# Activation-function warm-ups on the scalar engine, with a small operand tile and a semaphore to support them

A Trainium2 kernel in raw Bass, reviewed for correctness before it was run.

## The reference

~~~python
import numpy as np
import jax
import jax.numpy as jnp
def _softmax(x, axis=-1):
    return jax.nn.softmax(x, axis=axis)
def _gelu(x):
    return jax.nn.gelu(x, approximate=True)
def _silu(x):
    return jax.nn.silu(x)
def _sigmoid(x):
    return jax.nn.sigmoid(x)
def _layernorm(x, axis=-1, eps=1e-05):
    m = jnp.mean(x, axis=axis, keepdims=True)
    v = jnp.var(x, axis=axis, keepdims=True)
    return (x - m) / jnp.sqrt(v + eps)
def _scatter_add(tgt, idx, src, axis=0):
    return tgt.at[idx].add(src)
def _segment_sum(src, seg, n):
    return jax.ops.segment_sum(src, seg, n)
kernel_name = 'mk_metaformer_d2_conv_nhwc768_r4_4c4161'
def setup_inputs(seed: int=0):
    np.random.seed(seed)
    _w = jnp.asarray
    def _rec_inputs():
        import jax
        import jax.numpy as jnp
        _gk = jax.random.key(seed)
        x = -0.0002221 + 1 * jax.random.normal(jax.random.fold_in(_gk, 1), (8, 16, 16, 192), jnp.float32)
        return x
    x = _rec_inputs()
    def _L0_conv_setup():
        import jax, jax.numpy as jnp
        import numpy as np
        WS = 14
        NH = 12
        DIM = 192
        key = jax.random.key(seed)
        ks = jax.random.split(key, 6)
        hd = DIM // NH
        return {'x': jax.random.normal(ks[0], (8, 16, 16, DIM), jnp.float32), 'qkv_w': jax.random.normal(ks[1], (3 * DIM, DIM), jnp.float32) * 0.02, 'qkv_b': jnp.zeros((3 * DIM,), jnp.float32), 'proj_w': jax.random.normal(ks[2], (DIM, DIM), jnp.float32) * 0.02, 'proj_b': jnp.zeros((DIM,), jnp.float32), 'rel_pos_h': jax.random.normal(ks[3], (2 * WS - 1, hd), jnp.float32) * 0.02, 'rel_pos_w': jax.random.normal(ks[4], (2 * WS - 1, hd), jnp.float32) * 0.02}
    _L0_conv_all = _L0_conv_setup()
    _L0_conv_in = {k: v for k, v in _L0_conv_all.items() if k in ('qkv_w', 'qkv_b', 'proj_w', 'proj_b', 'rel_pos_h', 'rel_pos_w')}
    del _L0_conv_all
    def _L0_ffn_setup():
        import jax, jax.numpy as jnp
        import numpy as np
        B, S, D_IN, D_HID, D_OUT = (32, 128, 192, 768, 192)
        key = jax.random.key(seed)
        k1, k2, k3, k4 = jax.random.split(key, 4)
        init_k = float(np.sqrt(1.0 / D_IN))
        init_k2 = float(np.sqrt(1.0 / D_HID))
        x = jax.random.normal(k1, (B, S, D_IN), dtype=jnp.float32)
        in_weight = jax.random.uniform(k2, (D_HID, D_IN), dtype=jnp.float32, minval=-init_k, maxval=init_k)
        in_bias = jax.random.uniform(k3, (D_HID,), dtype=jnp.float32, minval=-init_k, maxval=init_k)
        out_weight = jax.random.uniform(k4, (D_HID, D_OUT), dtype=jnp.float32, minval=-init_k2, maxval=init_k2)
        return {'x': x, 'in_weight': in_weight, 'in_bias': in_bias, 'out_weight': out_weight}
    _L0_ffn_all = _L0_ffn_setup()
    _L0_ffn_in = {k: v for k, v in _L0_ffn_all.items() if k in ('in_weight', 'in_bias', 'out_weight')}
    del _L0_ffn_all
    def _L1_conv_setup():
        import jax, jax.numpy as jnp
        import numpy as np
        B, H, W, C = (16, 32, 16, 192)
        NB = 4
        BS = C // NB
        SCALE = 0.02
        def _crandn(key, shape):
            kr, ki = jax.random.split(key)
            return (SCALE * jax.random.normal(kr, shape) + 1j * SCALE * jax.random.normal(ki, shape)).astype(jnp.complex64)
        def _crelu(z):
            return jax.lax.complex(jax.nn.relu(z.real), jax.nn.relu(z.imag))
        key = jax.random.key(seed)
        ks = jax.random.split(key, 8)
        x = jax.random.normal(ks[0], (B, H, W, C), dtype=jnp.float32)
        w1 = _crandn(ks[1], (NB, BS, BS))
        b1 = _crandn(ks[2], (NB, BS))
        w2 = _crandn(ks[3], (NB, BS, BS))
        b2 = _crandn(ks[4], (NB, BS))
        lim = 1.0 / np.sqrt(C)
        Wb = jax.random.uniform(ks[5], (C, C), minval=-lim, maxval=lim, dtype=jnp.float32)
        bb = jax.random.uniform(ks[6], (C,), minval=-lim, maxval=lim, dtype=jnp.float32)
        return {'x': x, 'w1': w1, 'b1': b1, 'w2': w2, 'b2': b2, 'Wb': Wb, 'bb': bb}
    _L1_conv_all = _L1_conv_setup()
    _L1_conv_in = {k: v for k, v in _L1_conv_all.items() if k in ('w1', 'b1', 'w2', 'b2', 'Wb', 'bb')}
    del _L1_conv_all
    def _L1_ffn_setup():
        import jax, jax.numpy as jnp
        import numpy as np
        TOP_K = 2
        key = jax.random.key(seed)
        ks = jax.random.split(key, 5)
        B, S, D, H, E = (1, 512, 192, 768, 8)
        x = jax.random.normal(ks[0], (B, S, D), dtype=jnp.float32)
        gate_w = jax.random.normal(ks[1], (E, D), dtype=jnp.float32) * 0.02
        w1 = jax.random.normal(ks[2], (E, D, H), dtype=jnp.float32) * 0.02
        b1 = jnp.zeros((E, H), dtype=jnp.float32)
        w2 = jax.random.normal(ks[3], (E, H, D), dtype=jnp.float32) * 0.02
        b2 = jnp.zeros((E, D), dtype=jnp.float32)
        return {'x': x, 'gate_w': gate_w, 'w1': w1, 'b1': b1, 'w2': w2, 'b2': b2}
    _L1_ffn_all = _L1_ffn_setup()
    _L1_ffn_in = {k: v for k, v in _L1_ffn_all.items() if k in ('gate_w', 'w1', 'b1', 'w2', 'b2')}
    del _L1_ffn_all
    return {'x': x, 'L0_conv_qkv_w': _L0_conv_in['qkv_w'], 'L0_conv_qkv_b': _L0_conv_in['qkv_b'], 'L0_conv_proj_w': _L0_conv_in['proj_w'], 'L0_conv_proj_b': _L0_conv_in['proj_b'], 'L0_conv_rel_pos_h': _L0_conv_in['rel_pos_h'], 'L0_conv_rel_pos_w': _L0_conv_in['rel_pos_w'], 'L0_ffn_in_weight': _L0_ffn_in['in_weight'], 'L0_ffn_in_bias': _L0_ffn_in['in_bias'], 'L0_ffn_out_weight': _L0_ffn_in['out_weight'], 'L1_conv_w1': _L1_conv_in['w1'], 'L1_conv_b1': _L1_conv_in['b1'], 'L1_conv_w2': _L1_conv_in['w2'], 'L1_conv_b2': _L1_conv_in['b2'], 'L1_conv_Wb': _L1_conv_in['Wb'], 'L1_conv_bb': _L1_conv_in['bb'], 'L1_ffn_gate_w': _L1_ffn_in['gate_w'], 'L1_ffn_w1': _L1_ffn_in['w1'], 'L1_ffn_b1': _L1_ffn_in['b1'], 'L1_ffn_w2': _L1_ffn_in['w2'], 'L1_ffn_b2': _L1_ffn_in['b2']}
def reference(x, L0_conv_qkv_w, L0_conv_qkv_b, L0_conv_proj_w, L0_conv_proj_b, L0_conv_rel_pos_h, L0_conv_rel_pos_w, L0_ffn_in_weight, L0_ffn_in_bias, L0_ffn_out_weight, L1_conv_w1, L1_conv_b1, L1_conv_w2, L1_conv_b2, L1_conv_Wb, L1_conv_bb, L1_ffn_gate_w, L1_ffn_w1, L1_ffn_b1, L1_ffn_w2, L1_ffn_b2):
    import jax
    import jax.numpy as jnp
    def _L0_conv_ref(x, qkv_w, qkv_b, proj_w, proj_b, rel_pos_h, rel_pos_w):
        import jax, jax.numpy as jnp
        import numpy as np
        WS = 14
        NH = 12
        DIM = 192
        B, H, W, C = x.shape
        ws, nh = (WS, NH)
        hd = C // nh
        scale = hd ** (-0.5)
        pad_h = -H % ws
        pad_w = -W % ws
        xp = jnp.pad(x, ((0, 0), (0, pad_h), (0, pad_w), (0, 0)))
        Hp, Wp = (H + pad_h, W + pad_w)
        nwh, nww = (Hp // ws, Wp // ws)
        win = xp.reshape(B, nwh, ws, nww, ws, C).transpose(0, 1, 3, 2, 4, 5)
        win = win.reshape(B * nwh * nww, ws, ws, C)
        Bw = win.shape[0]
        N = ws * ws
        qkv = win.reshape(Bw, N, C) @ qkv_w.T + qkv_b
        qkv = qkv.reshape(Bw, N, 3, nh, hd).transpose(2, 0, 3, 1, 4)
        qkv = qkv.reshape(3, Bw * nh, N, hd)
        q, k, v = (qkv[0], qkv[1], qkv[2])
        attn = jnp.einsum('bnd,bmd->bnm', q * scale, k)
        coords = jnp.arange(ws)[:, None] - jnp.arange(ws)[None, :] + (ws - 1)
        Rh = rel_pos_h[coords]
        Rw = rel_pos_w[coords]
        rq = q.reshape(Bw * nh, ws, ws, hd)
        rel_h = jnp.einsum('bhwc,hkc->bhwk', rq, Rh)
        rel_w = jnp.einsum('bhwc,wkc->bhwk', rq, Rw)
        attn = (attn.reshape(-1, ws, ws, ws, ws) + rel_h[:, :, :, :, None] + rel_w[:, :, :, None, :]).reshape(-1, N, N)
        attn = jax.nn.softmax(attn, axis=-1)
        out = (attn @ v).reshape(Bw, nh, ws, ws, hd).transpose(0, 2, 3, 1, 4)
        out = out.reshape(Bw, ws, ws, C)
        out = out @ proj_w.T + proj_b
        xo = out.reshape(B, nwh, nww, ws, ws, C).transpose(0, 1, 3, 2, 4, 5)
        xo = xo.reshape(B, Hp, Wp, C)
        return xo[:, :H, :W, :]
    def _L0_ffn_ref(x, in_weight, in_bias, out_weight):
        import jax, jax.numpy as jnp
        import numpy as np
        B, S, D_IN, D_HID, D_OUT = (32, 128, 192, 768, 192)
        lead = x.shape[:-1]
        xt = x.reshape(-1, in_weight.shape[1])
        h = jax.nn.gelu(jnp.einsum('td,hd->th', xt, in_weight) + in_bias, approximate=False)
        out = jnp.einsum('th,ho->to', h, out_weight)
        return out.reshape(*lead, out_weight.shape[1])
    def _L1_conv_ref(x, w1, b1, w2, b2, Wb, bb):
        import jax, jax.numpy as jnp
        import numpy as np
        B, H, W, C = (16, 32, 16, 192)
        NB = 4
        BS = C // NB
        SCALE = 0.02
        def _crandn(key, shape):
            kr, ki = jax.random.split(key)
            return (SCALE * jax.random.normal(kr, shape) + 1j * SCALE * jax.random.normal(ki, shape)).astype(jnp.complex64)
        def _crelu(z):
            return jax.lax.complex(jax.nn.relu(z.real), jax.nn.relu(z.imag))
        Bsz, Hh, Ww, Cc = x.shape
        nb, bs = (w1.shape[0], w1.shape[1])
        bias = x @ Wb.T + bb
        xb = x.reshape(Bsz, Hh, Ww, nb, bs)
        xf = jnp.fft.rfftn(xb, axes=(1, 2), norm='ortho')
        y = jnp.einsum('bhwnd,ndk->bhwnk', xf, w1) + b1
        y = _crelu(y)
        y = jnp.einsum('bhwnd,ndk->bhwnk', y, w2) + b2
        out = jnp.fft.irfftn(y, s=(Hh, Ww), axes=(1, 2), norm='ortho')
        return out.reshape(Bsz, Hh, Ww, Cc) + bias
    def _L1_ffn_ref(x, gate_w, w1, b1, w2, b2):
        import jax, jax.numpy as jnp
        import numpy as np
        TOP_K = 2
        B, S, D = x.shape
        E, _, H = w1.shape
        T = B * S
        K = TOP_K
        xf = x.reshape(T, D)
        logits = xf @ gate_w.T
        probs = jax.nn.softmax(logits, axis=-1)
        top_w, top_i = jax.lax.top_k(probs, K)
        top_w = top_w / (jnp.sum(top_w, axis=-1, keepdims=True) + 1e-09)
        flat_e = top_i.reshape(-1)
        flat_w = top_w.reshape(-1)
        tok_idx = jnp.repeat(jnp.arange(T), K)
        order = jnp.argsort(flat_e)
        se = flat_e[order]
        pt = tok_idx[order]
        pw = flat_w[order]
        counts = jax.ops.segment_sum(jnp.ones(T * K, jnp.int32), se, num_segments=E)
        starts = jnp.concatenate([jnp.zeros((1,), jnp.int32), jnp.cumsum(counts)[:-1]])
        pos = jnp.arange(T * K) - starts[se]
        cap = T * K
        padded = jnp.zeros((E, cap, D), x.dtype).at[se, pos].set(xf[pt])
        hidden = jax.nn.gelu(jnp.einsum('ecd,edh->ech', padded, w1) + b1[:, None, :], approximate=False)
        out = jnp.einsum('ech,ehd->ecd', hidden, w2) + b2[:, None, :]
        expert_out = out[se, pos] * pw[:, None]
        final = jnp.zeros((T, D), x.dtype).at[pt].add(expert_out)
        return final.reshape(B, S, D)
    def _gn(v, G=32, eps=1e-05):
        B_, H_, W_, C_ = v.shape
        g = v.reshape(B_, H_, W_, G, C_ // G)
        m = jnp.mean(g, axis=(1, 2, 4), keepdims=True)
        s = jnp.var(g, axis=(1, 2, 4), keepdims=True)
        return ((g - m) / jnp.sqrt(s + eps)).reshape(v.shape)
    def _ln_c(v, eps=1e-06):
        m = jnp.mean(v, axis=-1, keepdims=True)
        s = jnp.var(v, axis=-1, keepdims=True)
        return (v - m) / jnp.sqrt(s + eps)
    def _ln_t(v, eps=1e-05):
        m = jnp.mean(v, axis=-1, keepdims=True)
        s = jnp.var(v, axis=-1, keepdims=True)
        return (v - m) / jnp.sqrt(s + eps)
    def _to_tokens(v):
        B_, H_, W_, C_ = v.shape
        return v.reshape(B_, H_ * W_, C_)
    def _from_tokens(t, like):
        return t.reshape(like.shape)
    x = x + _L0_conv_ref(_ln_c(x), L0_conv_qkv_w, L0_conv_qkv_b, L0_conv_proj_w, L0_conv_proj_b, L0_conv_rel_pos_h, L0_conv_rel_pos_w)
    t = _to_tokens(x)
    t = t + _L0_ffn_ref(_ln_t(t), L0_ffn_in_weight, L0_ffn_in_bias, L0_ffn_out_weight)
    x = _from_tokens(t, x)
    x = x + _L1_conv_ref(_ln_c(x), L1_conv_w1, L1_conv_b1, L1_conv_w2, L1_conv_b2, L1_conv_Wb, L1_conv_bb)
    t = _to_tokens(x)
    t = t + _L1_ffn_ref(_ln_t(t), L1_ffn_gate_w, L1_ffn_w1, L1_ffn_b1, L1_ffn_w2, L1_ffn_b2)
    x = _from_tokens(t, x)
    return x
_drawn_inputs = setup_inputs
def setup_inputs(seed=0):
    import zlib
    import numpy as np
    out = dict(_drawn_inputs(seed))
    spreads = {'L0_conv_qkv_b': (0.0, 0.285),
     'L0_conv_proj_b': (0.0, 0.1),
     'L1_ffn_b1': (0.0, 0.437),
     'L1_ffn_b2': (0.0, 0.1)}
    factors = {'L0_conv_qkv_w': 7.385,
     'L0_conv_rel_pos_h': 8.0,
     'L0_conv_rel_pos_w': 8.0,
     'L0_ffn_in_bias': 3.302}
    for name, (base, spread) in spreads.items():
        noise = np.random.default_rng([zlib.crc32(name.encode()), seed]).standard_normal(out[name].shape)
        drawn = base * np.exp(spread * noise) if base else spread * noise
        out[name] = jnp.asarray(drawn.astype(out[name].dtype))
    for name, factor in factors.items():
        out[name] = (out[name] * factor).astype(out[name].dtype)
    return out
~~~

## The kernel before

This version passed the check below.

Parts that the change does not touch are left out, as marked.

~~~python
from contextlib import ExitStack
import concourse.bass as bass
from concourse import mybir
F32 = mybir.dt.float32
BF16 = mybir.dt.bfloat16
I32 = mybir.dt.int32
ALU = mybir.AluOpType
ACT = mybir.ActivationFunctionType
X = mybir.AxisListType.X
ds = bass.ds
P = 128
NIMG = 8
SIDE = 16
TOK = SIDE * SIDE
NTOK = NIMG * TOK
NT = NTOK // P
D = 192
C = 96
WS = 14
WIN = WS * WS
NH = 12
HD = 16
NPAIR = NH // 2
MAINC = WS * SIDE
EDGE = TOK - WIN
PAD0 = P
PAD1 = WIN - PAD0
KBLK = TOK + PAD1
KCOLS = PAD0 + NIMG * KBLK
HALF = 64
KROWS = HALF + 48
AUG = 48
HID = 768
HT = HID // P
FREQ = SIDE * (SIDE // 2 + 1)
FT = FREQ // 2
NE = 8
NTILE = 39
CAP = NTOK + P
FREE = NE * CAP
GROUPS = NT // 4
DX = D + 4
XB = 4
BIG = -1.0e30
MAX_AT = [range(a, b) for a, b in ((0, 2), (2, 4), (4, 6), (6, 9), (9, 13), (13, 17), (17, 20))] + [range(0)] * 3
MAX_BANKS = (0, 1, 7)
LINKS = 31
INVERT_AT = 2
TURN_AT = 7
PRODUCT_AT = {3: 0, 4: 1, 6: 2, 8: 3}
def metaformer(nc, a, out):
    with ExitStack() as ctx:
        def sb(name, shape, dt=F32, stack=ctx):
            return stack.enter_context(nc.sbuf_tensor(name, shape, dt))
        def sem(name):
            return ctx.enter_context(nc.semaphore(name))
        def dram(name, shape, dt=F32):
            return nc.dram_tensor(name, shape, dt, kind="Internal").ap()
        ps = ctx.enter_context(nc.psum_tensor("ps", [P, 8, 512], F32))
        q_d = [dram(f"q_d{k}", (D, NTOK), dt) for k, dt in enumerate((F32, BF16))]
        k_d = [dram(f"k_d{k}", (D, KCOLS), dt) for k, dt in enumerate((F32, BF16))]
        rel_d = [[dram(f"rel{r}_d{k}", (NH * WS, NTOK), dt) for r in "hw"] for k, dt in enumerate((F32, BF16))]
        o_d = dram("o_d", (D, NTOK))
        xs_d = dram("xs_d", (FREE + P, DX))
        x = sb("x", [P, NT, D])
        ident = sb("ident", [P, P])
        stat = sb("stat", [P, NT, 6])
        mv = sb("mv", [P, NT, 2])
        rstd = sb("rstd", [P, NT])
        att = ExitStack()
        v_all = sb("v_all", [P, 2 * NIMG + NIMG + 1, D], stack=att)
        vp = sb("vp", [P, 2, 2 * NIMG + NIMG + 1, 2, 32], stack=att)
        qa = sb("qa", [KROWS, 2, NTOK], stack=att)
        qb = sb("qb", [KROWS, 2, NTOK], BF16, stack=att)
        ka = sb("ka", [KROWS, 2, 2, KCOLS], stack=att)
        kb = sb("kb", [KROWS, 2, 2, KCOLS], BF16, stack=att)
        negm = sb("negm", [P, 2, 32], stack=att)
        nege = sb("nege", [P, 2, 8], stack=att)
        mrow = sb("mrow", [16, 2, WIN], stack=att)
        erow = sb("erow", [8, 2, P], stack=att)
        pre = ExitStack()
        qt = sb("qt", [C, 2, NTOK], stack=pre)
        relh = sb("relh", [C, WS, 84], stack=pre)
        relw = sb("relw", [C, WS, 84], stack=pre)
        lowq = sb("lowq", [C, 2, NTOK], BF16, stack=pre)
        rels = sb("rels", [84, 2, NTOK], stack=pre)
        proj = ExitStack()
        xn1 = sb("xn1", [P, 2, 2, D], stack=proj)
        xt1 = sb("xt1", [C + 1, 2, 2, KBLK], stack=proj)
        pad_x = sb("pad_x", [C + 1, 2, PAD0], stack=proj)
        wqkv = sb("wqkv", [C + 1, 2, 3 * D], stack=proj)
        kst = sb("kst", [C, 2, 2, KBLK], stack=proj)
        kpad = sb("kpad", [C, 2, PAD0], stack=proj)
        lowk = sb("lowk", [C, 2, 2, KBLK], BF16, stack=proj)
        lowp = sb("lowp", [C, 2, PAD0], BF16, stack=proj)
        proj.close()
        lowr = sb("lowr", [84, 2, NTOK], BF16, stack=pre)
        pre.close()
        pt = sb("pt", [98, 8, 2 * WIN], stack=att)
        pte = sb("pte", [P, 2, 2, NIMG * EDGE], stack=att)
        ot = sb("ot", [P, 2, 512], stack=att)
        rsum = sb("rsum", [P, 512], stack=att)
        carry = sb("carry", [1, 1], stack=att)
        att.close()
        def memory(offset, end):
            pos = [offset]
            def place(name, shape, dt=F32):
                t = nc.alloc_sbuf_tensor_at(name, shape, dt, offset=pos[0])
                size = 4
                for n in shape[1:]:
                    size *= n
                pos[0] += -(-size // 32) * 32
                assert pos[0] <= end
                return t
            return place
        w1e = sb("w1e", [C + 1, NE, 2, HID])
        w2e = sb("w2e", [P, NE, HT, D])
        b2e = sb("b2e", [P, NE, D])
        up = memory(181376, 229376)
        ao = up("ao", [C + 1, 2, NTOK])
        wproj = up("wproj", [C + 1, 2, D])
        win = up("win", [C + 1, 2, HID])
        wout = up("wout", [P, HT, D])
        xt = up("xt", [C + 1, 2, 512])
        wb = up("wb", [C + 1, 2, D])
        dft = up("dft", [P, 2, 2 * FREQ])
        idft = up("idft", [FT, 2, 2, TOK])
        aw1 = up("aw1", [C, 2, 3, C])
        aw2 = up("aw2", [C, 2, 2, 2, C])
        ab1 = up("ab1", [C, 2, 2])
        ab2 = up("ab2", [FT, 4 * C])
        down = memory(122048, 181376)
        xn = down("xn", [P, 4, D])
        xf = down("xf", [C, 2, 2, 2, FREQ])
        y1 = down("y1", [C, 2, 2, 2, FREQ])
        y2 = down("y2", [FT, 2, 2, 4 * C])
        ht = down("ht", [P, HT, 512])
        gate = down("gate", [C, 2, NE])
        tri = down("tri", [P, P])
        ones = down("ones", [P, P])
        rev = down("rev", [P, 4, NE])
        step128 = down("step128", [P, NE, 40])
        scan0 = down("scan0", [P, NE, 4])
        first_slot = down("first_slot", [P, NE])
        places = down("places", [P, NT])
        slot_i = [down(f"slot_i{k}", [P, 2, 4], I32) for k in range(2)]
        place_i = down("place_i", [P, 2], I32)
        st4 = down("st4", [P, 4, 6])
        mv4 = down("mv4", [P, 4, 2])
        rstd4 = down("rstd4", [P, 4])
        g = {n: down("g_" + n, [P, 4, NE]) for n in
             ("logit", "sub", "exp", "prob", "eq", "one1", "one2", "rest", "both", "tot", "cum", "slot", "t")}
        v4 = {n: down("v_" + n, [P, 4]) for n in ("max", "sum", "rsum", "m1", "k1", "m2", "k2", "den", "rden",
                                                  "w1", "w2", "s1", "s2")}
        v8 = {n: down("e_" + n, [P, NE]) for n in ("next", "cnt", "padded", "end")}
        next_i = down("next_i", [P, NE], I32)
        above = down("above", [P, NE, 40])
        ended = down("ended", [P, 40, NE])
        tile = {n: down("tile_" + n, [P, 40]) for n in ("ended", "begin", "used", "inside", "slot", "expert", "rev")}
        tile_slot = down("tile_slot_i", [P, 40], I32)
        texp_i = down("texp_i", [P, 40], I32)
        wrow = down("wrow", [P, 2])
        rows = [down(f"rows{k}", [P, 4, DX]) for k in range(2)]
        carry4 = down("carry4", [1, 1])
        xtm = down("xtm", [C, 2, 512])
        xst = down("xst", [C + 1, 2, P])
        over_ht = memory(122048 + 4 * (4 * D + 2 * 4 * 2 * FREQ + 16 * C), 122048 + 34 * 1024)
        xs = over_ht("xs", [P, XB, DX])
        hs = over_ht("hs", [P, HID])
        hts = over_ht("hts", [P, HT, P])
        ys = over_ht("ys", [P, 2, D])
        yb = over_ht("yb", [P, D])
        names = ("x_in0 x_in1 x_in2 x_in3 ident_in rel_in w1_in w2_in w3_in "
                 "stat_ok aggr_ok var_ok sd_ok rstd_ok ones_ok zero_ok "
                 "n1 t1 xt1_ok q1_ps k1_ps v1_ps q1_ok k1_ok v1_ok k1_out0 k1_out1 q1_out kp_out vset "
                 "rel_ps relh_ok relw_ok rel_out0 rel_out1 low_ok k1_low q1_low c_low0 c_low1 "
                 "const_in lb0 lb1 lf0 lf1 v_pair vones "
                 "m_ps m_red m_turned m_row_ok m_in t_ps t_exp pv o_rec o_shuf o_ok o_out o_last0 o_last1 "
                 "ao_in ao_last p_ps res n4 t4 xt4_ok h_ps h_ok f_ps "
                 "a_x a_xf a_p1 a_y1 a_p2 a_y2 a_out moe_in xz "
                 "n_stat n_aggr n_var n_sd n_inv g_n g_t g_xt g_ps gchain g_exp g_both g_col g_rank g_run g_slot g_tab sc "
                 "scattered tchain free_in res_out "
                 "xs_in0 xs_in1 xs_in2 xs_in3 e_t e_xt e_h e_g e_ht e_hts e_y e_yb e_place e_wd e_w e_ys added")
        s = {n: sem(n) for n in names.split()}
        from_one = ("xt1_ok q1_ok k1_ok k1_low v1_ok t1 k1_out0 k1_out1 o_ok t_exp pv o_out res t4 f_ps "
                    "a_x a_y2 a_out scattered e_ys").split()
        block = ctx.enter_context(nc.Block())
        def rel_done(eng, r):
            eng.wait_ge(s[("relh_ok", "relw_ok")[r % 2]], (8, 5)[r % 2] * (r // 2 + 1))
        def keys_stored(eng):
            for k in range(2):
                eng.wait_ge(s[f"k1_out{k}"], 1 + 16 * 4 * (NIMG // 2))
            eng.wait_ge(s["kp_out"], 64)
        def rel_copies(eng, copy, r):
            kind = r % 2
            out_ = rels[:, kind, :].rearrange("p (b t) -> p b t", b=NIMG)
            for j in range(4):
                eng.wait_ge(s["rel_ps"], 4 * r + j + 1)
                bank = ps[0:84, 4 * kind + j, :]
                if kind == 0:
                    rows = bank.rearrange("p (r x) -> p r x", r=4)
                    n = NIMG * WS
                    copy(out_[:, :, 4 * WS * j:4 * WS * (j + 1)].rearrange("p b (r w) -> p r b w", r=4),
                         rows[:, :, 0:n].rearrange("p r (b w) -> p r b w", b=NIMG), "relh_ok")
                    copy(out_[:, :, MAINC + 8 * j:MAINC + 8 * (j + 1)].rearrange("p b (r w) -> p r b w", r=4),
                         rows[:, :, n:P].rearrange("p r (b w) -> p r b w", b=NIMG), "relh_ok")
                else:
                    cols = bank.rearrange("p (r b h) -> p r b h", r=4, b=NIMG)
                    full = out_[:, :, 0:MAINC].rearrange("p b (h w) -> p w b h", w=WS)
                    if j < 3:
                        copy(full[:, 4 * j:4 * j + 4], cols, "relw_ok")
                    else:
                        copy(full[:, 12:14], cols[:, 0:2], "relw_ok")
                        copy(out_[:, :, MAINC:].rearrange("p b (h w) -> p w b h", w=2), cols[:, 2:4], "relw_ok")
        def low_rows(n):
            return (qb[:, n, :], qa[:, n, :]), (kb[:, n, 0, :], ka[:, n, 0, :]), (kb[:, n, 1, :], ka[:, n, 1, :])
        def key_cols(b):
            return PAD0 + b * KBLK
        @block.sync
        def _(sp):
            for name in from_one:
                sp.sem_inc(s[name], 1)
            def tokens(j):
                sp.dma_start(x[:, 4 * j:4 * j + 4, :], a["xp"].rearrange("t p d -> p t d")[:, 4 * j:4 * j + 4, :]
                             ).then_inc(s[f"x_in{j}"], 16)
            tokens(0)
            sp.dma_start(ident[:], a["ident"]).then_inc(s["ident_in"], 16)
            sp.dma_start(wqkv[:], a["wqkv"]).then_inc(s["w1_in"], 16)
            for j in range(1, 4):
                tokens(j)
            sp.dma_start(relh[:], a["relh"]).then_inc(s["rel_in"], 16)
            sp.dma_start(relw[:], a["relw"]).then_inc(s["rel_in"], 16)
            sp.wait_ge(s["zero_ok"], 8)
            for n in range(2):
                for e in range(2):
                    sp.dma_start(qa[e * HALF + 44:e * HALF + 48, n, :], a["qconst"]).then_inc(s["const_in"], 16)
                    sp.dma_start(ka[e * HALF + 16:e * HALF + 48, n, e, :], a["kconst"]).then_inc(s["const_in"], 16)
            sp.dma_start(xs_d[FREE:, :], a["free_rows"]).then_inc(s["free_in"], 16)
            with sp.Fori(0, NIMG // 2) as it:
                for u in range(2):
                    sp.wait_ge(s["k1_low"], 1 + 2 * it + u + 1)
                    for gq in range(2):
                        sp.dma_start(k_d[0][gq * C:(gq + 1) * C, ds(PAD0 + KBLK * u + it * (2 * KBLK), KBLK)],
                                     kst[:, u, gq, :]).then_inc(s[f"k1_out{u}"], 16)
                        sp.dma_start(k_d[1][gq * C:(gq + 1) * C, ds(PAD0 + KBLK * u + it * (2 * KBLK), KBLK)],
                                     lowk[:, u, gq, :]).then_inc(s[f"k1_out{u}"], 16)
            sp.wait_ge(s["q1_ok"], 1 + NIMG)
# ... lines 248 to 263 left out
            def load_pair(p, n, low, queries_keys=True, positions=True):
                Q, K = (qb, kb) if low else (qa, ka)
# ... lines 266 to 304 left out
            for dst, name in ((wproj, "wproj"), (win, "win"), (wout, "wout"), (wb, "wb"), (dft, "dft"), (idft, "idft"),
                              (ab1, "ab1")):
                sp.dma_start(dst[:], a[name]).then_inc(s["w2_in"], 16)
            sp.dma_start(aw1[:, :, 0:2, :], a["aw1"]).then_inc(s["w2_in"], 16)
            sp.dma_start(aw2[:, :, 0, :, :], a["aw2"]).then_inc(s["w2_in"], 16)
            sp.dma_start(aw2[:, :, 1, 1, :], a["aw2"][:, :, 0, :]).then_inc(s["w2_in"], 16)
            sp.dma_start(ab2[:], a["ab2"].broadcast_to([FT, 4 * C])).then_inc(s["w2_in"], 16)
            def pair_step(p, n, more, rows=True):
                if more:
# ... lines 314 to 353 left out
            for e in range(NE):
                sp.dma_start(w1e[:, e, :, :], a["w1e"][:, e, :, :]).then_inc(s["w3_in"], 16)
                sp.dma_start(w2e[:, e, :, :], a["w2e"][:, e, :, :]).then_inc(s["w3_in"], 16)
            sp.dma_start(b2e[:].rearrange("p e d -> p (e d)"), a["b2e"].broadcast_to([P, NE * D])).then_inc(s["w3_in"], 16)
            sp.wait_ge(s["res"], 1 + 3 * NT // 2)
            sp.dma_start(out[0:NT].rearrange("t p d -> p t d"), x[:]).then_inc(s["res_out"], 16)
# ... lines 360 to 381 left out
        def _(pool):
            done = [0]
            def alone(ins):
                ins.then_inc(s["zero_ok"], 1)
                done[0] += 1
                pool.wait_ge(s["zero_ok"], done[0])
            alone(nc.gpsimd.memset(xt1[:], 0.0))
            alone(nc.gpsimd.memset(pad_x[:], 0.0))
            alone(nc.gpsimd.memset(xt1[C:C + 1, :, :, :], 1.0))
            alone(nc.gpsimd.memset(pad_x[C:C + 1, :, :], 1.0))
            alone(nc.gpsimd.memset(vp[:, :, :, :, HD:], 1.0))
            for n in range(2):
                alone(nc.gpsimd.memset(ka[:, n, :, :], 0.0))
            alone(nc.gpsimd.memset(qa[:], 0.0))
            pool.wait_ge(s["const_in"], 16 * 8)
            for k, (dst, src) in enumerate(low_rows(0)):
                nc.gpsimd.tensor_copy(dst, src).then_inc(s["c_low0"], 1)
                pool.wait_ge(s["c_low0"], k + 1)
            def values(p, nbuf):
                for lo, hi, rows in ((0, 2 * NIMG, 98), (2 * NIMG, 3 * NIMG + 1, P)):
                    nc.gpsimd.tensor_copy(
                        vp[0:rows, nbuf, lo:hi, :, 0:HD],
                        v_all[0:rows, lo:hi, ds(p * 32, 32)].rearrange("p k (e d) -> p k e d", e=2)
                    ).then_inc(s["v_pair"], 1)
                    pool.wait_ge(s["v_pair"], p * 2 + (1 if lo == 0 else 2))
            pool.wait_ge(s["v1_ok"], 1 + 2 * NIMG + 1)
            values(0, 0)
            values(1, 1)
            lates = [0]
            def late_op(ins):
                ins.then_inc(s["ones_ok"], 1)
                lates[0] += 1
                pool.wait_ge(s["ones_ok"], lates[0])
            keys_stored(pool)
            pool.wait_ge(s["q1_out"], 64)
            for k in range(2):
                pool.wait_ge(s[f"rel_out{k}"], 64)
            late_op(nc.gpsimd.memset(ao[C:C + 1, :, :], 1.0))
            late_op(nc.gpsimd.memset(xt[C:C + 1, :, :], 1.0))
            pool.wait_ge(s["w2_in"], 16 * 11)
            late_op(nc.gpsimd.tensor_scalar(aw1[:, :, 2, :], aw1[:, :, 1, :], -1.0, None, ALU.mult))
            late_op(nc.gpsimd.tensor_scalar(aw2[:, :, 1, 0, :], aw2[:, :, 0, 1, :], -1.0, None, ALU.mult))
            with pool.Fori(0, NPAIR // 2 - 1) as it:
                for nbuf in range(2):
                    pool.wait_ge(s["pv"], 1 + 10 * it + 5 * nbuf + 5)
                    values(2 * it + 2 + nbuf, nbuf)
            for k in range(2):
                pool.wait_ge(s[f"o_last{k}"], 64)
            nc.gpsimd.memset(ones[:], 1.0).then_inc(s["xz"], 1)
            pool.wait_ge(s["xz"], 1)
            nc.gpsimd.memset(xst[C:C + 1, :, :], 1.0).then_inc(s["xz"], 1)
            for group in range(GROUPS):
                last = group == GROUPS - 1
                pool.wait_ge(s["g_slot"], 2 * group + 2)
                pool.wait_ge(s["g_col"], 4 * group + 4)
                for t in range(4):
                    for k in range(2):
                        nc.gpsimd.indirect_dma_start(
                            xs_d[:, :], bass.IndirectOffsetOnAxis(ap=slot_i[last][:, k, t:t + 1], axis=0),
                            rows[last][:, t, :], None).then_inc(s["sc"], 16)
                pool.wait_ge(s["sc"], 128 * (group + 1))
                pool.sem_inc(s["scattered"], 1)
            pool.wait_ge(s["res_out"], 32)
            acc = out.rearrange("t p d -> (t p) d")
            for j in range(NTILE):
                pool.wait_ge(s["e_ys"], 1 + j + 1)
                if j:
                    pool.wait_ge(s["added"], 16 * j)
                nc.gpsimd.indirect_dma_start(
                    acc, bass.IndirectOffsetOnAxis(ap=place_i[:, j % 2:j % 2 + 1], axis=0), ys[:, j % 2, :], None,
                    compute_op=ALU.add).then_inc(s["added"], 16)
            pool.wait_ge(s["added"], 16 * NTILE)
        @block.scalar
        def _(act):
            def copy(dst, src, done):
                nc.scalar.activation(dst, src, ACT.Copy).then_inc(s[done], 1)
            parts = [0]
            def deviation(lo, hi):
                parts[0] += 1
                act.wait_ge(s["var_ok"], parts[0])
                nc.scalar.activation(rstd[:, lo:hi], rstd[:, lo:hi], ACT.Sqrt).then_inc(s["sd_ok"], 1)
            act.wait_ge(s["zero_ok"], 4)
            deviation(0, 4)
            def turned_image(i, u):
                act.wait_ge(s["t1"], 1 + i + 1)
                copy(xt1[0:C, u, :, 0:TOK], ps[0:C, u, :].rearrange("p (c t) -> p c t", c=2), "xt1_ok")
            def queries(i, u, first):
                act.wait_ge(s["q1_ps"], i + 1)
                copy(qt[:, :, ds(first, TOK)], ps[0:C, 2, :].rearrange("p (g t) -> p g t", g=2), "q1_ok")
            turned_image(0, 0)
            deviation(4, NT)
            with act.Fori(0, NIMG // 2 - 1) as it:
                for u in range(2):
                    turned_image(2 * it + u + 1, 1 - u)
                    queries(2 * it + u, u, u * TOK + it * (2 * TOK))
            turned_image(NIMG - 1, 1)
            act.wait_ge(s["const_in"], 16 * 8)
            low = low_rows(1)
            copy(*low[0], "c_low1")
            queries(NIMG - 2, 0, (NIMG - 2) * TOK)
            copy(*low[1], "c_low1")
            queries(NIMG - 1, 1, (NIMG - 1) * TOK)
            copy(*low[2], "c_low1")
            act.wait_ge(s["q1_ok"], 1 + NIMG)
            nc.scalar.activation(lowq[:], qt[:], ACT.Copy).then_inc(s["q1_low"], 1)
            rel_copies(act, copy, 1)
            def exps(p, n, more):
                for tu in range(20):
                    if tu == 2 * TURN_AT and more:
                        turn_max(p + 1, 1 - n)
                    act.wait_ge(s["t_ps"], 20 * p + tu + 1)
                    if tu < 4:
                        dst, src = pte[:, tu // 2, tu % 2, :], ps[:, 2 + tu % 2, 0:NIMG * EDGE]
                    else:
                        dst, src = pt[:, (tu - 4) % 8, :], ps[0:98, 2 + tu % 2, 0:2 * WIN]
                    nc.scalar.activation(dst, src, ACT.Exp).then_inc(s["t_exp"], 1)
            def turn_max(p, n):
                act.wait_ge(s["m_turned"], p + 1)
                nc.scalar.activation(mrow[:, n, :], ps[0:16, 4, 0:WIN], ACT.Copy).then_inc(s["m_row_ok"], 1)
                nc.scalar.activation(erow[:, n, :], ps[0:8, 4, 2 * P:3 * P], ACT.Copy).then_inc(s["m_row_ok"], 1)
            turn_max(0, 0)
            act.wait_ge(s["rel_out1"], 32)
            rel_copies(act, copy, 3)
            with act.Fori(0, NPAIR // 2 - 1) as it:
                for n in range(2):
                    exps(2 * it + n, n, True)
            exps(NPAIR - 2, 0, True)
            exps(NPAIR - 1, 1, False)
            def turned_tokens(group):
                act.wait_ge(s["t4"], 1 + group + 1)
                for c in range(2):
                    copy(xt[0:C, c, :], ps[0:C, c, :], "xt4_ok")
            def gelus(it):
                for m in range(HT):
                    act.wait_ge(s["h_ps"], it * HT + m + 1)
                    if m == 0:
                        act.wait_ge(s["f_ps"], 1 + it * 2)
                    nc.scalar.activation(ht[:, m, :], ps[:, 2 + m % 3, :], ACT.Gelu).then_inc(s["h_ok"], 1)
            def spectrum(it, chunks=(0, 1)):
                for k in [2 * c + i for c in chunks for i in range(2)]:
                    act.wait_ge(s["a_x"], 1 + it * 4 + k + 1)
                    copy(xf[:, k // 2, k % 2, :, :].rearrange("p r f -> p (r f)"), ps[0:C, 2 + k, 0:2 * FREQ], "a_xf")
            def rectified(it):
                for k in range(4):
                    act.wait_ge(s["a_p1"], it * 4 + k + 1)
                    nc.scalar.activation(y1[:, k // 2, k % 2, :, :].rearrange("p i f -> p (i f)"),
                                         ps[0:C, 2 + k, 0:2 * FREQ], ACT.Relu,
                                         bias=ab1[:, k // 2, k % 2:k % 2 + 1]).then_inc(s["a_y1"], 1)
            def root(group):
                act.wait_ge(s["n_var"], group + 1)
                nc.scalar.activation(rstd4[:], rstd4[:], ACT.Sqrt).then_inc(s["n_sd"], 1)
            def turned_rows(group):
                act.wait_ge(s["g_t"], group + 1)
                for c in range(2):
                    copy(xtm[:, c, :], ps[0:C, c, :], "g_xt")
            def exponentials(group):
                act.wait_ge(s["gchain"], LINKS * group + 3)
                nc.scalar.activation(g["exp"][:], g["sub"][:], ACT.Exp).then_inc(s["g_exp"], 1)
            def mixing(it):
                spectrum(it, (0,))
                root(it - 1)
                act.wait_ge(s["a_out"], 1 + it * 2)
                turned_tokens(it + GROUPS)
                spectrum(it, (1,))
                turned_rows(it - 1)
                rectified(it)
                exponentials(it - 1)
            deviation(0, NT // 2)
            act.wait_ge(s["ones_ok"], 2)
            turned_tokens(0)
            deviation(NT // 2, NT)
            with act.Fori(0, GROUPS - 1) as it:
                gelus(it)
                turned_tokens(it + 1)
            gelus(GROUPS - 1)
            deviation(0, NT - 4)
            deviation(NT - 4, NT)
            turned_tokens(GROUPS)
            spectrum(0)
            rectified(0)
            with act.Fori(1, GROUPS - 1) as it:
                mixing(it)
            mixing(GROUPS - 1)
            root(GROUPS - 1)
            turned_rows(GROUPS - 1)
            exponentials(GROUPS - 1)
            def gelu(j):
                for h in range(2):
                    act.wait_ge(s["e_h"], 2 * j + h + 1)
                    nc.scalar.activation(hs[:, 384 * h:384 * h + 384], ps[:, 1 + h, 0:384], ACT.Gelu
                                         ).then_inc(s["e_g"], 1)
            def turned(j):
                act.wait_ge(s["e_t"], j + 1)
                copy(xst[0:C, :, :], ps[0:C, 0, 0:2 * P].rearrange("p (c t) -> p c t", c=2), "e_xt")
            act.wait_ge(s["xz"], 2)
            turned(0)
            gelu(0)
            turned(1)
            with act.Fori(0, (NTILE - 3) // XB) as it:
                for u in range(XB):
                    gelu(XB * it + u + 1)
                    turned(XB * it + u + 2)
            gelu(NTILE - 2)
            turned(NTILE - 1)
            gelu(NTILE - 1)
        @block.vector
        def _(dve):
            def stats(t):
                nc.vector.bn_stats(stat[:, ds(t, 1), :], x[:, ds(t, 1), :]).then_inc(s["stat_ok"], 1)
            mvf = mv[:].rearrange("p t k -> p (t k)")
            def normal(dst, t):
                return nc.vector.tensor_scalar(dst, x[:, ds(t, 1), :], mvf[:, ds(t * 2, 1)], rstd[:, ds(t, 1)],
                                               ALU.subtract, ALU.mult)
            parts, aggrs = [0], [0]
            def variances(n, lo, hi, eps):
                dve.wait_ge(s["stat_ok"], NT * (n - 1) + hi)
                for t in range(lo, hi):
                    nc.vector.bn_aggr(mv[:, t, :], stat[:, t, :]).then_inc(s["aggr_ok"], 1)
                aggrs[0] += hi - lo
                dve.wait_ge(s["aggr_ok"], aggrs[0])
                nc.vector.tensor_scalar(rstd[:, lo:hi], mv[:, lo:hi, 1], eps, None, ALU.add).then_inc(s["var_ok"], 1)
            def inv_std(lo, hi):
                parts[0] += 1
                dve.wait_ge(s["sd_ok"], parts[0])
                nc.vector.reciprocal(rstd[:, lo:hi], rstd[:, lo:hi]).then_inc(s["rstd_ok"], 1)
                dve.wait_ge(s["rstd_ok"], parts[0])
            def first_stats(j):
                dve.wait_ge(s[f"x_in{j}"], 16)
                for t in range(4 * j, 4 * j + 4):
                    stats(t)
            first_stats(0)
            variances(1, 0, 4, 1e-6)
            inv_std(0, 4)
            def normal_image(u, t):
                for k in range(2):
                    normal(xn1[:, u, k:k + 1, :], t + k).then_inc(s["n1"], 1)
            normal_image(0, 0)
            normal_image(1, 2)
            for j in range(1, 4):
                first_stats(j)
            variances(1, 4, NT, 1e-6)
            inv_std(4, NT)
            def keys_values(i, u, outs, t2):
                dve.wait_ge(s["k1_ps"], i + 1)
                dve.wait_ge(s[f"k1_out{u}"], 1 + outs)
                nc.vector.tensor_scalar(kst[:, u, :, :], ps[0:C, 3:5, 0:KBLK], HD ** -0.5, None, ALU.mult
                                        ).then_inc(s["k1_ok"], 1)
                dve.wait_ge(s["k1_ok"], 1 + i + 1)
                nc.vector.tensor_copy(lowk[:, u], kst[:, u]).then_inc(s["k1_low"], 1)
                dve.wait_ge(s["v1_ps"], t2 + 1)
                nc.vector.tensor_copy(v_all[0:98, ds(t2, 2), :],
                                      ps[0:98, 5, 0:2 * D].rearrange("p (k d) -> p k d", k=2)).then_inc(s["v1_ok"], 1)
                dve.wait_ge(s["v1_ps"], t2 + 2)
                nc.vector.tensor_copy(v_all[:, ds(i + 2 * NIMG, 1), :], ps[:, 6:7, 0:D]).then_inc(s["v1_ok"], 1)
            with dve.Fori(0, NIMG // 2 - 1) as it:
                for u in range(2):
                    dve.wait_ge(s["t1"], 1 + 2 * it + u + 1)
                    normal_image(u, it * 4 + 2 * u + 4)
                    keys_values(2 * it + u, u, it * 64, it * 4 + 2 * u)
            for i in (NIMG - 2, NIMG - 1):
                keys_values(i, i % 2, 64 * (NIMG // 2 - 1), 2 * i)
            dve.wait_ge(s["k1_ps"], NIMG + 1)
            nc.vector.tensor_scalar(kpad[:], ps[0:C, 3, 0:2 * PAD0].rearrange("p (g t) -> p g t", g=2), HD ** -0.5, None,
                                    ALU.mult).then_inc(s["k1_ok"], 1)
            dve.wait_ge(s["k1_ok"], 1 + NIMG + 1)
            nc.vector.tensor_copy(lowp[:], kpad[:]).then_inc(s["k1_low"], 1)
            dve.wait_ge(s["v1_ps"], 2 * NIMG + 1)
            nc.vector.tensor_copy(v_all[:, 3 * NIMG, :], ps[:, 5, 0:D]).then_inc(s["v1_ok"], 1)
            def copy(dst, src, done):
                nc.vector.tensor_copy(dst, src).then_inc(s[done], 1)
            def relative(r):
                if r % 2 == 0:
                    if r >= 2:
                        dve.wait_ge(s["rel_out0"], 32)
                    rel_copies(dve, copy, r)
                rel_done(dve, r)
                if r >= 2:
                    dve.wait_ge(s[f"rel_out{r % 2}"], 32)
                copy(lowr[:, r % 2, :], rels[:, r % 2, :], "low_ok")
            for r in range(3):
                relative(r)
            def maxima(p, n, mu):
                dve.wait_ge(s["m_ps"], 20 * p + mu + 1)
                if mu < 16:
                    e, b = mu % 2, mu // 2
                    dst = negm[0:98, n, 8 * e + b:8 * e + b + 17:16]
                    src = ps[0:98, MAX_BANKS[mu % 3], 0:2 * WIN].rearrange("p (q k) -> p q k", q=2)
                else:
                    e, hb = (mu - 16) // 2, mu % 2
                    dst = nege[:, n, 4 * e + 2 * hb:4 * e + 2 * hb + 2]
                    src = ps[:, MAX_BANKS[mu % 3], :].rearrange("p (q k) -> p q k", q=2)
                nc.vector.tensor_reduce(dst, src, X, ALU.max, negate=True).then_inc(s["m_red"], 1)
            def invert(p, k, part):
                if part == 0:
                    dve.wait_ge(s["pv"], 1 + 5 * p + (3, 5)[k])
                    dve.wait_ge(s["o_ok"], 1 + 2 * p + k)
                cols = slice(P * part, P * part + P)
                nc.vector.reciprocal(rsum[:, cols], ps[:, 5 + k, cols]).then_inc(s["o_rec"], 1)
            def outputs(p, k):
                dve.wait_ge(s["o_rec"], 8 * p + 4 * k + 4)
                nc.vector.tensor_copy(carry[:], ident[0:1, 0:1])
# ... lines 683 to 836 left out
            def mixing(it, more):
# ... lines 838 to 844 left out
                mixed(it)
            dve.wait_ge(s["w2_in"], 16 * 11)
            dve.wait_ge(s["moe_in"], 16 * 7)
            nc.vector.tensor_copy(v8["next"][:], first_slot[:])
# ... lines 849 to 884 left out
            dve.wait_ge(s["g_tab"], 2)
            dve.wait_ge(s["w3_in"], 16 * (2 * NE + 1))
            def hidden(j):
                for h in range(2):
# ... lines 889 to 916 left out
        def _(pe):
            mm = nc.tensor.matmul
            def two(dst, lhs, rhs):
                mm(dst, lhs(0)[0:C], rhs(0)[0:C], start=True, stop=False)
                return mm(dst, lhs(1), rhs(1), start=False, stop=True)
            pe.wait_ge(s["ident_in"], 16)
            pe.wait_ge(s["zero_ok"], 4)
            def turn_image(i, u, first=False):
# ... lines 925 to 951 left out
            turn_image(0, 0, first=True)
            pe.wait_ge(s["w1_in"], 16)
            with pe.Fori(0, NIMG // 2 - 1) as it:
                for u in range(2):
# ... lines 956 to 966 left out
            two(ps[:, 5, 0:D], lambda c: pad_x[:, c, :], lambda c: wqkv[:, c, 2 * D:]).then_inc(s["v1_ps"], 1)
            pe.wait_ge(s["rel_in"], 32)
            pe.wait_ge(s["q1_ok"], 1 + NIMG)
            pe.wait_ge(s["k1_ok"], 1 + NIMG + 1)
# ... lines 971 to 1118 left out
            def turn(src):
# ... lines 1120 to 1122 left out
                last.then_inc(s["t4"], 1)
            pe.wait_ge(s["w2_in"], 16 * 11)
            pe.wait_ge(s["ones_ok"], 4)
            pe.wait_ge(s["ao_in"], 32)
# ... lines 1127 to 1263 left out
            pe.wait_ge(s["g_tab"], 1)
            pe.wait_ge(s["w3_in"], 16 * (2 * NE + 1))
            def turn_x(j, u, loaded):
                pe.wait_ge(s[f"xs_in{u}"], loaded)
# ... lines 1268 to 1410 left out
def kernel(**inputs):
# ... lines 1412 to 1416 left out
    a = {k: nc.dram_tensor("in_" + k, z.shape, mybir.dt.from_np(z.dtype), kind="ExternalInput").ap()
         for k, z in arrays.items()}
    out = nc.dram_tensor("out", (NT + 1, P, D), F32, kind="ExternalOutput").ap()
# ... lines 1420 to 1425 left out
~~~

## The change

Each switch of activation-table set costs a load on the scalar engine, and that load would otherwise fall on the critical path when the first Sqrt, Exp or Gelu of a phase arrives. The change issues a one-element activation of the coming function early, through `prepare(func)`, so that the table is loaded while the engine would be waiting. The dummy activations read one element of a persistent `spare` tile, set to 1.0 once by the vector engine, and write the other. No real operand or result is meant to change.

~~~diff
--- before.py
+++ after.py
@@ -66,8 +66,9 @@
         ident = sb("ident", [P, P])
         stat = sb("stat", [P, NT, 6])
         mv = sb("mv", [P, NT, 2])
         rstd = sb("rstd", [P, NT])
+        spare = sb("spare", [1, 2])
         att = ExitStack()
         v_all = sb("v_all", [P, 2 * NIMG + NIMG + 1, D], stack=att)
         vp = sb("vp", [P, 2, 2 * NIMG + NIMG + 1, 2, 32], stack=att)
         qa = sb("qa", [KROWS, 2, NTOK], stack=att)
@@ -169,9 +170,9 @@
         hs = over_ht("hs", [P, HID])
         hts = over_ht("hts", [P, HT, P])
         ys = over_ht("ys", [P, 2, D])
         yb = over_ht("yb", [P, D])
-        names = ("x_in0 x_in1 x_in2 x_in3 ident_in rel_in w1_in w2_in w3_in "
+        names = ("spare_ok x_in0 x_in1 x_in2 x_in3 ident_in rel_in w1_in w2_in w3_in "
                  "stat_ok aggr_ok var_ok sd_ok rstd_ok ones_ok zero_ok "
                  "n1 t1 xt1_ok q1_ps k1_ps v1_ps q1_ok k1_ok v1_ok k1_out0 k1_out1 q1_out kp_out vset "
                  "rel_ps relh_ok relw_ok rel_out0 rel_out1 low_ok k1_low q1_low c_low0 c_low1 "
                  "const_in lb0 lb1 lf0 lf1 v_pair vones "
@@ -454,8 +455,12 @@
         @block.scalar
         def _(act):
             def copy(dst, src, done):
                 nc.scalar.activation(dst, src, ACT.Copy).then_inc(s[done], 1)
+            def prepare(func):
+                nc.scalar.activation(spare[:, 1:2], spare[:, 0:1], func)
+            act.wait_ge(s["spare_ok"], 1)
+            prepare(ACT.Sqrt)
             parts = [0]
             def deviation(lo, hi):
                 parts[0] += 1
                 act.wait_ge(s["var_ok"], parts[0])
@@ -498,8 +503,9 @@
             def turn_max(p, n):
                 act.wait_ge(s["m_turned"], p + 1)
                 nc.scalar.activation(mrow[:, n, :], ps[0:16, 4, 0:WIN], ACT.Copy).then_inc(s["m_row_ok"], 1)
                 nc.scalar.activation(erow[:, n, :], ps[0:8, 4, 2 * P:3 * P], ACT.Copy).then_inc(s["m_row_ok"], 1)
+            prepare(ACT.Exp)
             turn_max(0, 0)
             act.wait_ge(s["rel_out1"], 32)
             rel_copies(act, copy, 3)
             with act.Fori(0, NPAIR // 2 - 1) as it:
@@ -544,17 +550,22 @@
                 turned_tokens(it + GROUPS)
                 spectrum(it, (1,))
                 turned_rows(it - 1)
                 rectified(it)
+                prepare(ACT.Exp)
                 exponentials(it - 1)
+                prepare(ACT.Sqrt)
+            prepare(ACT.Sqrt)
             deviation(0, NT // 2)
             act.wait_ge(s["ones_ok"], 2)
             turned_tokens(0)
             deviation(NT // 2, NT)
+            prepare(ACT.Gelu)
             with act.Fori(0, GROUPS - 1) as it:
                 gelus(it)
                 turned_tokens(it + 1)
             gelus(GROUPS - 1)
+            prepare(ACT.Sqrt)
             deviation(0, NT - 4)
             deviation(NT - 4, NT)
             turned_tokens(GROUPS)
             spectrum(0)
@@ -563,9 +574,11 @@
                 mixing(it)
             mixing(GROUPS - 1)
             root(GROUPS - 1)
             turned_rows(GROUPS - 1)
+            prepare(ACT.Exp)
             exponentials(GROUPS - 1)
+            prepare(ACT.Gelu)
             def gelu(j):
                 for h in range(2):
                     act.wait_ge(s["e_h"], 2 * j + h + 1)
                     nc.scalar.activation(hs[:, 384 * h:384 * h + 384], ps[:, 1 + h, 0:384], ACT.Gelu
@@ -604,8 +617,9 @@
                 parts[0] += 1
                 dve.wait_ge(s["sd_ok"], parts[0])
                 nc.vector.reciprocal(rstd[:, lo:hi], rstd[:, lo:hi]).then_inc(s["rstd_ok"], 1)
                 dve.wait_ge(s["rstd_ok"], parts[0])
+            nc.vector.memset(spare[:], 1.0).then_inc(s["spare_ok"], 1)
             def first_stats(j):
                 dve.wait_ge(s[f"x_in{j}"], 16)
                 for t in range(4 * j, 4 * j + 4):
                     stats(t)
~~~

## The check

The check is the build for the chip, then a run in the instruction-level simulator with its race detector on. The run must end, and the outputs must be finite and agree with the reference within bounds. The ways it can end:

A. it passes
B. a data race: two accesses to the same memory (SBUF, PSUM or DRAM) that nothing orders, a PSUM bank conflict among them
C. a semaphore race: a wait that different increments can meet, or an increment or clear that is not ordered with a wait and can change what the wait sees
D. deadlock or hang: instructions wait on each other for ever, whether the build finds the cycle, the simulator stops, or the run times out
E. NaN or inf turns up in an output or on the way
F. wrong values: finite, but they differ from the reference by more than the check allows
G. a read of memory that was never written or still holds another tile's data, or an access out of bounds
H. the build refuses the kernel: no space, an operand or instruction that the hardware rules do not allow, or a check of the builder such as low-precision accumulation
I. the chip stops the program with an error

## The review, before the run

**SBUF placement (first risk).** `spare = sb("spare", [1, 2])` is opened on `ctx` before `att`, so every later stack tensor moves up. That includes `w1e`, `w2e` and `b2e`, which are placed after `att.close()`. The `memory(...)` regions use literal addresses and do not move.

Bytes per partition ahead of `down`:
- `x` 12288, `ident` 512, `stat` 384, `mv` 128 and `rstd` 64 make 13376.
- `w1e` 49152, `w2e` 36864 and `b2e` 6144 make 92160.
- Together they make 105536. `down = memory(122048, 181376)` leaves 122048 − 105536 = 16512 below them, which is 16384 + 128.

The Trainium skill's SBUF page gives a 16 KiB descriptor scratch. The `up` tiles end at 229024, beyond 208 KiB, so that scratch must lie at the bottom. The other 128 bytes fit a few small built-in constants. On this reading `b2e` used to end exactly at 122048, with no slack.

With `spare` padded to 32 bytes, `b2e` ends at 122080. `xn` is the first tile of `down`, so `b2e[:, 7, 184:192]` and `xn[:, 0, 0:8]` become the same bytes. The assert in `place` checks only the upper end of its own region and cannot see this.

**Ordering of those bytes.** The sync queue loads `b2e` with `then_inc(s["w3_in"], 16)` after attention, before it waits for `res`. The visible waits on `w3_in` are in the vector and tensor streams just before the expert phase. `xn` is the staging tile for normalized tokens in the earlier FFN and mixing phases; those lines are left out. Nothing shown orders the `b2e` DMA against the vector writes or tensor reads of `xn`, and they had no reason to be ordered while disjoint. That is a DMA-against-engine race. Without a detector, expert 7's bias would hold normalized activations in eight columns, or the tokens would be damaged.

**Other regions after a 32-byte shift.**
- The late attention tiles end at 181056, now 181088, below `up` at 181376. Safe.
- The projection peak is 228224, now 228256, below 229376. Safe.
- Reuse of the `pre`/`proj` space by the `up` tiles stays behind `keys_stored`, `q1_out` and `rel_out`. No new trouble is visible.

**`spare` itself.** The vector engine runs `memset(spare[:], 1.0).then_inc(s["spare_ok"], 1)` before `first_stats(0)`. The scalar engine runs `act.wait_ge(s["spare_ok"], 1)` once before the first `prepare`. One increment meets one wait outside any loop, so there is no deadlock and no uninitialised read.

The second doubt is that `prepare` carries no increment and always writes `spare[:, 1:2]`. In `mixing`, `prepare(ACT.Exp)`, `exponentials(it - 1)` and `prepare(ACT.Sqrt)` follow each other. The `gchain` wait between them does not depend on the first dummy. Only program order on one engine separates these two writes. The existing `carry` copy in `outputs` is a similar unsignalled write, but it has waits on the engine's own `o_rec` between repeats. A strict detector could object here too.

**Semaphore counts.** No existing wait count changes: `prepare` increments nothing, and `deviation`, `root` and `exponentials` keep their indices. One more name leaves the total below the 256 on the core, of which some are reserved.

**Operands and numerics.** Sqrt, Exp and Gelu of 1.0 are finite, and the operands are one partition of fp32 at four-byte-aligned addresses. `prepare` is defined before every use, `mixing` included. The build is unlikely to refuse any of it. PSUM is untouched.

**Least trusted place:** the new stack allocation against the literal 122048. The conclusion would change only if the allocator's base were at least 32 bytes lower than inferred.

Chances: A 16%, B 70%, C 1%, D 1%, E 1%, F 7%, G 2%, H 2%, I 0%.

Forecast: B

## The result

The version failed with a data race.

~~~text
RaceCondition: Single-core race (core 0)
WRITE(b2e) without proper synchronization with prior op READ(xn_61) which is PE instruction #1317, but this WRITE is only synchronized with PE instructions through #1284. The current op is SDMA packets on HWDGE queue of SP (qSPDynamicHW) engines 0,1,2,3,4,5,6,7,8,9,10,11,12,13,14,15 (#249 on engine 0).
Prior Instruction I-5250 :  PE Matmult wait:S[n4]>=4 out=[dt.float32@ps_set:[[4096, 96], [1, 128]]] in=[dt.float32@ident_set:[[128, 128], [1, 128]], dt.float32@xn_61_set:[[768, 128], [1, 96]]] start_tensor_calc=True stop_tensor_calc=True is_transpose=True tile_size=(128, 128) tile_position=(0, 0) 
Current Instruction I-577 :  SP DMACopy out=[dt.float32@b2e_set:[[1536, 128], [1, 1536]]] in=[dt.float32@in_b2e_set:[[0, 128], [1, 1536]]] queue=qSPDynamicHW mode=Copy oob_is_err=True cce_op=AluOpType.bypass single_packet=False ant_dge_precooked=True  update:S[w3_in]+=16
~~~

## The repair

A later version passed the same check. Against the failing version:

~~~diff
--- before.py
+++ after.py
@@ -36,18 +36,19 @@
 FT = FREQ // 2
 NE = 8
 NTILE = 39
 CAP = NTOK + P
 FREE = NE * CAP
 GROUPS = NT // 4
 DX = D + 4
 XB = 4
 BIG = -1.0e30
+DOWN, UP = 122144, 181376
 MAX_AT = [range(a, b) for a, b in ((0, 2), (2, 4), (4, 6), (6, 9), (9, 13), (13, 17), (17, 20))] + [range(0)] * 3
 MAX_BANKS = (0, 1, 7)
 LINKS = 31
 INVERT_AT = 2
 TURN_AT = 7
 PRODUCT_AT = {3: 0, 4: 1, 6: 2, 8: 3}
 def metaformer(nc, a, out):
     with ExitStack() as ctx:
         def sb(name, shape, dt=F32, stack=ctx):
@@ -61,19 +62,19 @@
         k_d = [dram(f"k_d{k}", (D, KCOLS), dt) for k, dt in enumerate((F32, BF16))]
         rel_d = [[dram(f"rel{r}_d{k}", (NH * WS, NTOK), dt) for r in "hw"] for k, dt in enumerate((F32, BF16))]
         o_d = dram("o_d", (D, NTOK))
         xs_d = dram("xs_d", (FREE + P, DX))
         x = sb("x", [P, NT, D])
         ident = sb("ident", [P, P])
         stat = sb("stat", [P, NT, 6])
         mv = sb("mv", [P, NT, 2])
         rstd = sb("rstd", [P, NT])
-        spare = sb("spare", [1, 2])
+        spare = sb("spare", [1, 12])
         att = ExitStack()
         v_all = sb("v_all", [P, 2 * NIMG + NIMG + 1, D], stack=att)
         vp = sb("vp", [P, 2, 2 * NIMG + NIMG + 1, 2, 32], stack=att)
         qa = sb("qa", [KROWS, 2, NTOK], stack=att)
         qb = sb("qb", [KROWS, 2, NTOK], BF16, stack=att)
         ka = sb("ka", [KROWS, 2, 2, KCOLS], stack=att)
         kb = sb("kb", [KROWS, 2, 2, KCOLS], BF16, stack=att)
         negm = sb("negm", [P, 2, 32], stack=att)
         nege = sb("nege", [P, 2, 8], stack=att)
@@ -111,32 +112,32 @@
                 for n in shape[1:]:
                     size *= n
                 pos[0] += -(-size // 32) * 32
                 assert pos[0] <= end
                 return t
             return place
         w1e = sb("w1e", [C + 1, NE, 2, HID])
         w2e = sb("w2e", [P, NE, HT, D])
         b2e = sb("b2e", [P, NE, D])
-        up = memory(181376, 229376)
+        up = memory(UP, 229376)
         ao = up("ao", [C + 1, 2, NTOK])
         wproj = up("wproj", [C + 1, 2, D])
         win = up("win", [C + 1, 2, HID])
         wout = up("wout", [P, HT, D])
         xt = up("xt", [C + 1, 2, 512])
         wb = up("wb", [C + 1, 2, D])
         dft = up("dft", [P, 2, 2 * FREQ])
         idft = up("idft", [FT, 2, 2, TOK])
         aw1 = up("aw1", [C, 2, 3, C])
         aw2 = up("aw2", [C, 2, 2, 2, C])
         ab1 = up("ab1", [C, 2, 2])
         ab2 = up("ab2", [FT, 4 * C])
-        down = memory(122048, 181376)
+        down = memory(DOWN, UP)
         xn = down("xn", [P, 4, D])
         xf = down("xf", [C, 2, 2, 2, FREQ])
         y1 = down("y1", [C, 2, 2, 2, FREQ])
         y2 = down("y2", [FT, 2, 2, 4 * C])
         ht = down("ht", [P, HT, 512])
         gate = down("gate", [C, 2, NE])
         tri = down("tri", [P, P])
         ones = down("ones", [P, P])
         rev = down("rev", [P, 4, NE])
@@ -159,19 +160,19 @@
         ended = down("ended", [P, 40, NE])
         tile = {n: down("tile_" + n, [P, 40]) for n in ("ended", "begin", "used", "inside", "slot", "expert", "rev")}
         tile_slot = down("tile_slot_i", [P, 40], I32)
         texp_i = down("texp_i", [P, 40], I32)
         wrow = down("wrow", [P, 2])
         rows = [down(f"rows{k}", [P, 4, DX]) for k in range(2)]
         carry4 = down("carry4", [1, 1])
         xtm = down("xtm", [C, 2, 512])
         xst = down("xst", [C + 1, 2, P])
-        over_ht = memory(122048 + 4 * (4 * D + 2 * 4 * 2 * FREQ + 16 * C), 122048 + 34 * 1024)
+        over_ht = memory(DOWN + 4 * (4 * D + 2 * 4 * 2 * FREQ + 16 * C), DOWN + 34 * 1024)
         xs = over_ht("xs", [P, XB, DX])
         hs = over_ht("hs", [P, HID])
         hts = over_ht("hts", [P, HT, P])
         ys = over_ht("ys", [P, 2, D])
         yb = over_ht("yb", [P, D])
         names = ("spare_ok x_in0 x_in1 x_in2 x_in3 ident_in rel_in w1_in w2_in w3_in "
                  "stat_ok aggr_ok var_ok sd_ok rstd_ok ones_ok zero_ok "
                  "n1 t1 xt1_ok q1_ps k1_ps v1_ps q1_ok k1_ok v1_ok k1_out0 k1_out1 q1_out kp_out vset "
                  "rel_ps relh_ok relw_ok rel_out0 rel_out1 low_ok k1_low q1_low c_low0 c_low1 "
@@ -450,20 +451,22 @@
                     pool.wait_ge(s["added"], 16 * j)
                 nc.gpsimd.indirect_dma_start(
                     acc, bass.IndirectOffsetOnAxis(ap=place_i[:, j % 2:j % 2 + 1], axis=0), ys[:, j % 2, :], None,
                     compute_op=ALU.add).then_inc(s["added"], 16)
             pool.wait_ge(s["added"], 16 * NTILE)
         @block.scalar
         def _(act):
             def copy(dst, src, done):
                 nc.scalar.activation(dst, src, ACT.Copy).then_inc(s[done], 1)
+            prepared = [0]
             def prepare(func):
-                nc.scalar.activation(spare[:, 1:2], spare[:, 0:1], func)
+                prepared[0] += 1
+                nc.scalar.activation(spare[:, prepared[0]:prepared[0] + 1], spare[:, 0:1], func)
             act.wait_ge(s["spare_ok"], 1)
             prepare(ACT.Sqrt)
             parts = [0]
             def deviation(lo, hi):
                 parts[0] += 1
                 act.wait_ge(s["var_ok"], parts[0])
                 nc.scalar.activation(rstd[:, lo:hi], rstd[:, lo:hi], ACT.Sqrt).then_inc(s["sd_ok"], 1)
             act.wait_ge(s["zero_ok"], 4)
             deviation(0, 4)
~~~

## Which parts matter

Each of these was run through the same check:

- the repair without its part at lines 120 to 120 (from `up = memory(181376, 229376)`) of the failing version: passed the check
- the repair without its part at lines 168 to 168 (from `over_ht = memory(122048 + 4 * (4 * D + 2 * 4 * 2 * FREQ + 16 * C), 122`) of the failing version: passed the check
- only the part of the repair at lines 459 to 460 (from `def prepare(func):`) of the failing version: was refused by the build ("IndexError: slice (Some(2), Some(3), None) for dimension 1 is out of range [0, 2] for [1, 2] /   line 1436, in kernel: metaformer(nc, a, out) /   line 455, in metaformer: @block.scalar")
- the repair without its part at lines 70 to 70 (from `spare = sb("spare", [1, 2])`) of the failing version: was refused by the build ("IndexError: slice (Some(2), Some(3), None) for dimension 1 is out of range [0, 2] for [1, 2] /   line 1437, in kernel: metaformer(nc, a, out) /   line 456, in metaformer: @block.scalar")
- the repair without its part at lines 459 to 460 (from `def prepare(func):`) of the failing version: failed with a data race ("RaceCondition: Single-core race (core 0) / WRITE(spare) without proper synchronization with prior op WRITE(spare) which is Activation instruction #229, but this WRITE is only synchronized with Activation instructions through #224. / Prior Instruction I-1811 : ACT Activation out=[dt.float32@spare_set+1:[[12, 1], [1, 1]]] in=[dt.float32@spare_set:[[12, 1], [1, 1]], 0, 1, 0] func=ActivationFunctionType.Exp ")
- only the part of the repair at lines 45 to 45 (from `MAX_AT = [range(a, b) for a, b in ((0, 2), (2, 4), (4, 6), (6, 9), (9,`) of the failing version: failed with a data race, as before

## Why

**The fault.** The failing line is `spare = sb("spare", [1, 2])`, opened on `ctx` ahead of the attention stack. It moves every later stack-allocated tensor up, including `w1e`, `w2e` and `b2e`. The line `down = memory(122048, 181376)` places `xn` at a literal address that does not move.

**The arithmetic.** Per partition, `x`, `ident`, `stat`, `mv` and `rstd` take 13376 bytes and `w1e`, `w2e` and `b2e` take 92160. Below 122048 that leaves 16512 bytes, which fits the descriptor scratch and a few small constants. On that reading `b2e` used to end exactly at 122048. Eight more bytes, rounded to 32, put its end at 122080, so the tail of `b2e` lies on the first floats of `xn`. The assert in `place` tests only the upper end of its own region and cannot see this.

**The message.** The prior access is a transpose reading `xn_61_set:[[768, 128], [1, 96]]`, which has no offset and so starts at the first byte of `xn`. The current access is the DMA that fills all of `b2e`. The DMA is ordered only after tensor-engine instructions up to #1284, and the read is #1317. Nothing had to order the two while the tiles were disjoint.

**What cures it.** `DOWN, UP = 122144, 181376` together with `down = memory(DOWN, UP)` moves `xn` up by 96 bytes. On the same reading the enlarged `spare` takes 64 after rounding, so 32 bytes are left. This separates the tiles and is a real cure. The constant alone, unused, failed as before. The run without the `prepare` part no longer reported `b2e`; its report was a different race. No run shown omits the `down` line alone.

**The second race.** That report is WRITE(spare) against WRITE(spare), with #229 as the prior access and ordering only through #224. In the scalar block, counting activations from one:
- #1 to #29 run from the first `prepare` to the one before `turn_max(0, 0)`.
- `turn_max(0, 0)` and `rel_copies(act, copy, 3)` reach #36.
- The six `exps`, with five `turn_max` calls, reach #166.
- The FFN phase, up to its last `gelus`, reaches #202.
- `prepare`, two deviations, two copies, `spectrum(0)` and `rectified(0)` reach #215.
- In `mixing(1)`, the second `turned_rows` copy is #224, `rectified` is #225 to #228, and `prepare(ACT.Exp)` is #229.

The next write of the column is that trip's `prepare(ACT.Sqrt)`. The `gchain` wait in `exponentials` covers #224, presumably through the gate logits made from `xtm`, but not #229. In the repair, `prepared[0]` gives each of the eleven `prepare` calls made while the kernel is built its own column (the two trips of the `mixing` loop share theirs), and `[1, 12]` makes room. The two parts belong together: either one left out of the repair failed or was refused. No one reads those columns, so this part satisfies the checker more than it protects a value.

**No part in it.** The `up` line changes nothing in value. The `over_ht` line keeps the overlay exactly on `ht`. Dropping either one still passed; dropping both was not run.

**Not settled.** No address is printed, so the exact end of `b2e` and the 32-byte rounding of stack tensors are inferred. The earlier version passed and this one put `b2e` on `xn`, which suggests that `b2e` ended at or below 122048 before the change and above it after; the runs do not fix the values further.

## On a chip

The overlap of `b2e` and `xn` would most likely do harm on a chip, though the lines that write `xn` are not printed. Later writes of `xn` would replace the last columns of expert 7's bias, or the DMA would damage normalized tokens; this rests on the placement code and on the Trainium skill, "Trainium Architecture — The Big Picture", which calls unsynchronised access to the same memory a real hazard. The repeated write of the `spare` column would probably harm nothing, because the code never reads it and the Trainium skill, "PSUM — Partial Sum Buffer", describes the scalar queue as strict FIFO.

## The review in hindsight

The review was right in letter and cause. The deciding step was to add up the bytes below the literal base: "Together they make 105536. `down = memory(122048, 181376)` leaves 122048 − 105536 = 16512 below them". It then noticed that the assert guards only the upper end, and that nothing printed ordered the `b2e` DMA against `xn`. The tool named that same pair.

It also singled out the consecutive writes of `spare[:, 1:2]` in `mixing`, and said that the `gchain` wait "does not depend on the first dummy". The run without the `prepare` part reported that race. The review left it as a second doubt ("A strict detector could object here too"), which was proportionate, since it was not the first failure.

The account of the 128 bytes beyond the scratch as "a few small built-in constants" was an inference. The review marked the dependence by saying what would change its conclusion, so this is not a real flaw.

## What to carry to other kernels

When a change adds even a few bytes to a stack of allocated tensors, add up the sizes up to every region placed at a literal address, because an assert on the region's upper end says nothing about what reaches its start. Tiles that were disjoint need not have had any ordering between them, so an overlap of a few floats can show up as a race between apparently unrelated instructions. A dummy write that increments nothing is still a write to the race detector: two of them to one element on the scalar engine need a wait or an explicit drain that covers the first, or separate elements.
